# A change to a kernel

A Trainium2 kernel in Tile for eight cores. Each change is traced through the code before it is run; then its result is given, and at the end why.

## The inputs

From the reference program:

~~~python
kernel_name = 'mk_xattn_ffn_d2_seqx_r4_aa91db'
~~~

The reference program's inputs, by name, type and shape, before any split over the cores:

~~~text
x: bfloat16 [4, 512, 256]
ctx_1024: bfloat16 [4, 1024, 256]
L0_xattn_cos: bfloat16 [1024, 32]
L0_xattn_sin: bfloat16 [1024, 32]
L0_xattn_ln_lat_g: bfloat16 [256]
L0_xattn_ln_lat_b: bfloat16 [256]
L0_xattn_ln_ctx_g: bfloat16 [256]
L0_xattn_ln_ctx_b: bfloat16 [256]
L0_xattn_Wq: bfloat16 [256, 1024]
L0_xattn_Wkv: bfloat16 [256, 2048]
L0_xattn_Wo: bfloat16 [1024, 256]
L0_xattn_bo: bfloat16 [256]
L0_ffn_router_w: bfloat16 [8, 256]
L0_ffn_router_b: bfloat16 [8]
L0_ffn_expert_w: bfloat16 [8, 256, 256]
L0_ffn_expert_b: bfloat16 [8, 256]
L1_xattn_Wq: bfloat16 [256, 16, 64]
L1_xattn_bq: bfloat16 [16, 64]
L1_xattn_Wk: bfloat16 [256, 16, 64]
L1_xattn_bk: bfloat16 [16, 64]
L1_xattn_Wv: bfloat16 [256, 16, 64]
L1_xattn_bv: bfloat16 [16, 64]
L1_xattn_Wo: bfloat16 [16, 64, 256]
L1_xattn_bo: bfloat16 [256]
L1_ffn_Wq: bfloat16 [256, 512]
L1_ffn_Wk: bfloat16 [256, 512]
L1_ffn_Ws: bfloat16 [256, 40]
L1_ffn_Wd: bfloat16 [256, 40]
L1_ffn_Wv: bfloat16 [5, 256, 64]
L1_ffn_Wo: bfloat16 [5, 64, 256]
~~~

## The kernel

This version passes the check below. Parts that the changes do not touch are left out, as marked.

~~~python
import concourse.bass as bass
import concourse.tile as tile
from concourse import mybir
from concourse import replica_groups as RG
from concourse.masks import make_identity
BF = mybir.dt.bfloat16
F32 = mybir.dt.float32
U32 = mybir.dt.uint32
AF = mybir.ActivationFunctionType
ALU = mybir.AluOpType
AX = mybir.AxisListType
POOL = mybir.EngineType.Pool
EPS = 1e-5
# ... lines 14 to 33 left out
def kernel(tc, ins, outs):
    nc = tc.nc
    ins = {k: v[:] for k, v in ins.items()}
    PE, ACT, DVE, PL, SP = nc.tensor, nc.scalar, nc.vector, nc.gpsimd, nc.sync
    import contextlib
    from collections import deque
    I32 = mybir.dt.int32
    with contextlib.ExitStack() as es:
        W = es.enter_context(tc.sbuf_pool(name="w", bufs=1))
        R = es.enter_context(tc.sbuf_pool(name="r", bufs=3))
        ps = es.enter_context(tc.psum_pool(name="ps", bufs=2))
        es.enter_context(tc.manual_schedule())
        def wt(name, shape, dt=BF, tag=None):
            return W.tile(shape, dt, name=name, tag=tag or name, bufs=1)
        def pm(name, tag):
            return ps.tile([128, 512], F32, name=name, tag=tag, bufs=1)
        def pmb(name, tag):
            return ps.tile([128, 1024], BF, name=name, tag=tag, bufs=1)
        ctx = wt("ctx", [128, 4, 256])
        SP.dma_start(out=ctx[:], in_=ins["ctx_1024"][0].rearrange("(n p) d -> p n d", p=128))
        xin = wt("xin", [128, 2, 256])
        wkv0 = wt("wkv0", [128, 2, 2048], tag="A")
# ... lines 56 to 58 left out
        vrow, flat, r0 = {}, {}, 0
        for nm in ("L0_xattn_ln_ctx_g", "L0_xattn_ln_ctx_b", "L0_xattn_ln_lat_g", "L0_xattn_ln_lat_b", "L1_xattn_bq", "L1_xattn_bk", "L1_xattn_bv"):
            src = ins[nm]
# ... lines 62 to 75 left out
        SP.dma_start(out=cs[:, :, 2, :], in_=ins["L0_xattn_cos"].rearrange("(n p) d -> p n d", p=128))
        SP.dma_start(out=cs[:, :, 1, :], in_=ins["L0_xattn_sin"].rearrange("(n p) d -> p n d", p=128))
# ... lines 78 to 82 left out
        SP.dma_start(out=wkv0[:, :, 1024:1536], in_=kvsrc[:, :, 1024:1536])
        SP.dma_start(out=wkv0[:, :, 512:1024], in_=kvsrc[:, :, 512:1024])
        SP.dma_start(out=wq0[:, :, 512:1024], in_=q0src[:, :, 512:1024])
        SP.dma_start(out=wkv0[:, :, 1536:2048], in_=kvsrc[:, :, 1536:2048])
# ... lines 87 to 91 left out
        wv1 = load_w("wv1", ins["L1_xattn_Wv"].rearrange("d h k -> d (h k)"), 1024)
        ew = wt("ew", [128, 8, 2, 256], tag="B")
        SP.dma_start(out=ew[:], in_=ins["L0_ffn_expert_w"].rearrange("e (b p) d -> p e b d", p=128))
        wo0 = wt("wo0", [128, 8, 256])
        SP.dma_start(out=wo0[:], in_=ins["L0_xattn_Wo"].rearrange("(k p) f -> p k f", p=128))
        bo0 = wt("bo0", [1, 256])
        SP.dma_start(out=bo0[:], in_=ins["L0_xattn_bo"].unsqueeze(0))
        for nm in ("L1_xattn_bk", "L1_xattn_bq", "L1_xattn_bv"):
            vload(SP, nm)
        rw = wt("rw", [8, 256])
# ... lines 102 to 109 stand in the diff
        wkf = load_w("wkf", ins["L1_ffn_Wk"], 512)
        wsd = wt("wsd", [128, 2, 80])
        SP.dma_start(out=wsd[:, :, 0:40], in_=ins["L1_ffn_Ws"].rearrange("(k p) f -> p k f", p=128))
        SP.dma_start(out=wsd[:, :, 40:80], in_=ins["L1_ffn_Wd"].rearrange("(k p) f -> p k f", p=128))
# ... lines 114 to 118 left out
        SP.dma_start(out=wof[:, 0:2, :], in_=woflat[0:256, :].rearrange("(n p) f -> p n f", p=128))
        SP.dma_start(out=wof[0:64, 2, :], in_=woflat[256:320, :])
        late = {}
        def late_weights():
            late["wq1"] = a = wt("wq1", [128, 2, 1024], tag="wq")
            SP.dma_start(out=a[:], in_=ins["L1_xattn_Wq"].rearrange("(k p) h f -> p k (h f)", p=128))
            late["wo1"] = b = wt("wo1", [128, 8, 256], tag="wks")
# ... lines 126 to 136 stand in the diff
        PL.iota(iota8[:], pattern=[[1, 8]], base=0, channel_multiplier=0, allow_small_or_imprecise_dtypes=True)
# ... lines 138 to 144 stand in the diff
        k0r = [wt(f"k0r{g}", [128, 2, 512]) for g in range(4)]
        v0o = [wt(f"v0o{g}", [128, 4, 8, 65]) for g in range(2)]
        v0r = [wt(f"v0r{g}", [128, 4, 8, 65]) for g in range(2)]
        k1o = [wt(f"k1o{g}", [128, 2, 512]) for g in range(4)]
        k1r = [wt(f"k1r{g}", [128, 2, 512]) for g in range(4)]
        v1o = [wt(f"v1o{g}", [128, 4, 8, 65]) for g in range(2)]
        v1r = [wt(f"v1r{g}", [128, 4, 8, 65]) for g in range(2)]
        kfo = [wt(f"kfo{g}", [128, 4, 128]) for g in range(2)]
        kfr = [wt(f"kfr{g}", [128, 4, 128]) for g in range(2)]
        vfo = [wt(f"vfo{g}", [128, 8, 65]) for g in range(2)]
        vfr = [wt(f"vfr{g}", [128, 8, 65]) for g in range(2)]
# ... lines 156 to 163 left out
        def send(dst, src):
            s = cc.sems[sem_no[0]]
            sem_no[0] += 1
            for arm in tc.SwitchCoreId([POOL], n=128):
                cc.remote_dma(dst[:], src[:], remote_sem=s, **_route(arm, (arm.logical % 8) ^ 1))
            pending.append((dst, s))
        def recv(dst):
# ... lines 171 to 201 stand in the diff
                PE.transpose(p[:, k * 128:(k + 1) * 128], xn[:, k * 128:(k + 1) * 128], ident[:])
            return p
        def evac2(p):
            t = R.tile([128, 2, 128], BF, name="xnT", tag="xnT")
            DVE.tensor_copy(t[:], p[:, 0:256].rearrange("p (k t) -> p k t", k=2))
# ... lines 207 to 222 stand in the diff
        def swap_halves(hf, e0, e1):
            cols = slice(hf * 512, (hf + 1) * 512)
            for q, eng in ((0, e0), (1, e1)):
                for k in range(2):
# ... lines 227 to 229 left out
        swap_halves(0, ACT.copy, ACT.copy)
        PL.tensor_scalar(out=cs[:, :, 0, :], in0=cs[:, :, 1, :], scalar1=-1.0, scalar2=None, op0=ALU.mult)
        crep = wt("crep", [128, 4, 2, 4, 32])
        PL.tensor_copy(crep[:, :, 0], cs[:, :, 2, :].unsqueeze(2).to_broadcast([128, 4, 4, 32]))
# ... lines 234 to 240 stand in the diff
        DVE.tensor_scalar(out=ctxnT[:, 0, :], in0=pc[:, 0:512], scalar1=vcol("L0_xattn_ln_ctx_g", 0), scalar2=vcol("L0_xattn_ln_ctx_b", 0), op0=ALU.mult, op1=ALU.add)
        ACT.activation(out=ctxnT[:, 1, :], in_=pc[:, 512:1024], func=AF.Identity, scale=vcol("L0_xattn_ln_ctx_g", 1), bias=vcol("L0_xattn_ln_ctx_b", 1))
        ropeT = wt("ropeT", [128, 2, 512])
        pr = ps.tile([128, 2, 1024], BF, name="pr", tag="sc", bufs=2)
        for j in range(2):
            for i in range(4):
# ... lines 247 to 254 stand in the diff
            yield 1.05
            t1 = R.tile([128, 512], BF, name="t1", bufs=2)
# ... lines 257 to 263 stand in the diff
            for _ in g:
# ... lines 265 to 275 stand in the diff
            ln = R.tile([128, 256], BF, name="ln", tag="xn")
            DVE.tensor_scalar(out=ln[:], in0=xin[:, i, :], scalar1=xmv[:, i, 0:1], scalar2=rr[:, i:i + 1], op0=ALU.subtract, op1=ALU.mult)
            for k in range(2):
                PE.transpose(pl_[:, k, i * 128:(i + 1) * 128], ln[:, k * 128:(k + 1) * 128], ident[:])
        for k in range(2):
# ... lines 281 to 292 stand in the diff
                    PE.matmul(p[:, j * 256:(j + 1) * 256], wq0[:, k, pr_ * 128:(pr_ + 1) * 128], latT[:, k, :], start=(k == 0), stop=(k == 1))
            yield 0.53
            ACT.copy(q0[g][:], p[:].rearrange("p (j t) -> p j t", j=2))
        def v_task(dst, rem, lhs, w, off, hh, engs, bank):
            for i in range(4):
                p = pm("pv_", bank())
                for k in range(2):
                    PE.matmul(p[:], lhs[:, k, i * 128:(i + 1) * 128], w[:, k, off + hh * 512:off + (hh + 1) * 512], start=(k == 0), stop=(k == 1))
# ... lines 301 to 307 stand in the diff
                self.gen, self.lane, self.done, self.name = gen, lane, False, name
                tasks[name] = self
                lanes[lane].append(self)
        def step(lane):
            q = lanes[lane]
            while q:
                try:
                    return next(q[0].gen)
                except StopIteration:
                    q[0].done = True
                    q.popleft()
            return None
        def ensure(names):
            for nm in names:
                t = tasks[nm]
                n = 0
                while not t.done:
                    step(t.lane)
                    n += 1
                    assert n < 200, nm
        class Slot:
            def __init__(self, scores, cols, clip, pv, post, needs, needs_pv, rv=()):
                self.scores, self.cols, self.clip, self.pv, self.post = scores, cols, clip, pv, post
                self.needs, self.needs_pv, self.rv = needs, needs_pv, rv
                self.s = self.P = None
        def emit_scores(sl):
            ensure(sl.needs)
            sl.s = ps.tile([128, 2, 512], F32, name="s", tag="sc", bufs=2)
            sl.scores(sl.s)
        def emit_exp(sl):
            sl.P = R.tile([128, 2, 512], BF, name="P", tag="P", bufs=4)
            n = sl.cols
            ACT.activation(out=sl.P[:, :, 0:n], in_=sl.s[:, :, 0:n], func=AF.Exp, scale=0.125)
        def emit_clip(sl):
            if sl.clip:
                DVE.tensor_scalar(out=sl.P[:], in0=sl.P[:], scalar1=CLIP_LO, scalar2=CLIP_HI, op0=ALU.max, op1=ALU.min)
# ... lines 344 to 374 stand in the diff
            banks = {}
            left = {}
            out = []
            for pair, t, g in order:
                left[(pair // 2, t)] = left.get((pair // 2, t), 0) + 1
            for pair, t, g in order:
                def scores(s, pair=pair, t=t, g=g):
                    kt = (kr if g else ko)[pair // 2]
                    if g:
                        recv(kt)
                    for i in range(4):
                        for h in range(2):
                            rows = slice(64 * h, 64 * h + 64)
                            PE.matmul(s[:, h, i * 128:(i + 1) * 128], kt[rows, pair % 2, i * 128:(i + 1) * 128], q(pair, t)[rows], start=True, stop=True)
                def pv(P, pair=pair, t=t, g=g):
# ... lines 390 to 396 stand in the diff
                        recv(vt)
                    left[key] -= 1
                    for i in range(4):
                        for h in range(2):
                            PE.matmul(o[:, 2 * (pair % 2) + h, :], P[:, h, i * 128:(i + 1) * 128], vt[:, i, (pair % 4) * 2 + h, :], start=first and i == 0 and h == 0, stop=(g == 1 and i == 3), skip_group_check=True)
                def post(pair=pair, t=t):
                    key = (pair // 2, t)
                    if left[key] or (L, t, pair // 2) in normed:
                        return
                    normed.add((L, t, pair // 2))
                    o = banks[key]
                    rc = R.tile([128, 4], F32, name="rc")
                    DVE.reciprocal(out=rc[:], in_=o[:, :, 64])
                    DVE.tensor_tensor(out=on[L][t][:, 4 * (pair // 2):4 * (pair // 2) + 4, :], in0=o[:, :, 0:64], in1=rc[:].unsqueeze(2).to_broadcast([128, 4, 64]), op=ALU.mult)
                out.append(Slot(scores, 512, L == 0, pv, post, kneed(pair, t), vneed(pair)))
            return out
        ewT = wt("ewT", [128, 2, 8, 256])
# ... lines 414 to 420 stand in the diff
                            c = (k * 2 + j) * 256 + b * 128
# ... lines 422 to 428 stand in the diff
            DVE.tensor_copy(rwT[:], p[:, 0:16].rearrange("p (k e) -> p k e", k=2))
        def oproj(L, t, wo, bias, resid, tagT, tagO, res):
            oT = R.tile([128, 8, 128], BF, name="oT", tag="oT", bufs=2)
            po = None
            for g in range(4):
                while (L, t, g) not in normed:
                    yield 0.0
                p = pmb("oTp", tagT)
                for j in range(2):
                    pr_ = 2 * g + j
                    PE.transpose(p[:, j * 128:(j + 1) * 128], on[L][t][:, 2 * pr_:2 * pr_ + 2, :].rearrange("p h f -> p (h f)"), ident[:])
                yield 0.14
                DVE.tensor_copy(oT[:, 2 * g:2 * g + 2, :], p[:, 0:256].rearrange("p (k t) -> p k t", k=2))
                if tagO != tagT or g == 3:
                    if po is None:
                        po = pm("po", tagO)
                        PE.matmul(po[:, 0:256], ones[:], bias()[:], start=True, stop=False)
                    for k in (range(2 * g, 2 * g + 2) if tagO != tagT else range(8)):
                        PE.matmul(po[:, 0:256], oT[:, k, :], wo()[:, k, :], start=False, stop=(k == 7))
                    yield 0.3 if tagO != tagT else 1.2
            xo = R.tile([128, 256], F32, name="xo", tag="xres", bufs=4)
            DVE.tensor_tensor(out=xo[:], in0=po[:, 0:256], in1=resid(), op=ALU.add)
            res.append(xo)
        x1, x2, x3 = [[], []], [[], []], [[], []]
# ... lines 453 to 517 stand in the diff
            DVE.tensor_scalar(out=k1o[pr_ // 2][:, pr_ % 2, :], in0=p[:], scalar1=vcol("L1_xattn_bk", pr_), scalar2=None, op0=ALU.add)
            if pr_ % 2 == 1:
# ... lines 520 to 548 stand in the diff
            DVE.tensor_tensor(out=bo1v[:], in0=p[0:1, 0:256], in1=bo1[:], op=ALU.add)
        qf = {}
        mo = [wt(f"mo{t}", [128, 8, 5]) for t in range(2)]
        def top2(l, out, name):
# ... lines 553 to 558 left out
            DVE.tensor_tensor(out=E[:], in0=E[:], in1=tri[:].unsqueeze(1).to_broadcast([128, 8, 5, 5]), op=ALU.mult)
            DVE.tensor_tensor(out=G[:], in0=G[:], in1=E[:], op=ALU.add)
            rk = R.tile([128, 8, 5], F32, name=name + "rk", tag="rk")
            DVE.reduce_sum(out=rk[:], in_=G[:], axis=AX.X)
# ... lines 563 to 581 stand in the diff
            yield 0.95
            gl = R.tile([128, 2, 8, 5], F32, name="gl")
            DVE.tensor_copy(gl[:], pg[:, 0:80].rearrange("p (a h e) -> p a h e", a=2, e=5))
            ACT.copy(kfo[t][:], pk[:].rearrange("p (j t) -> p j t", j=4))
            send(kfr[t], kfo[t])
            xv = R.tile([128, 5, 64], BF, name="xv", bufs=2)
# ... lines 588 to 594 stand in the diff
            qf[t] = wt(f"qf{t}", [128, 4, 128], tag=f"q0_{t}")
            ACT.copy(qf[t][:], pq[:].rearrange("p (j t) -> p j t", j=4))
            mv_ = R.tile([128, 8, 5], F32, name="mv_")
            top2(gl[:, 0], mv_[:], nm + "v")
            DVE.tensor_scalar(out=sg[:], in0=sg[:], scalar1=1.0, scalar2=None, op0=ALU.add)
# ... lines 600 to 611 stand in the diff
            ACT.copy(vfo[t][:, :, 0:64], pvv[:].rearrange("p (h f) -> p h f", f=64))
# ... lines 613 to 657 stand in the diff
                    PE.matmul(p[0:n, b * 128:(b + 1) * 128], tmo[t][:, h].rearrange("p e f -> p (e f)")[:, b * 128:b * 128 + n], ident[:], start=(h == 0), stop=(h == 7))
# ... lines 659 to 665 stand in the diff
            DVE.tensor_tensor(out=yout[:, t, :], in0=po[:, 0:256], in1=x3[t][0][:], op=ALU.add)
            s = cc.sems[16 + t]
            for arm in tc.SwitchCoreId([POOL], n=128):
                cc.remote_dma(gat[:, arm.logical % 8, t, :], yout[:, t, :], remote_sem=s, **_route(arm, 0))
        def out_store(t):
            total = sum(_engines(r, 0) for r in range(8))
            for arm in tc.SwitchCoreId([POOL], n=128):
                if arm.logical % 8 == 0:
                    cc.wait_inc(cc.sems[16 + t], total, acquire=[gat[:, :, t, :]])
            SP.dma_start(out=outs[0].rearrange("b (h n p) f -> p (b h) n f", h=2, n=2)[:, :, t, :], in_=gat[:, :, t, :])
        act4 = [ACT.copy] * 4
        dve4 = [DVE.tensor_copy] * 4
        mix4 = [ACT.copy, DVE.tensor_copy] * 2
        run(q0_task(0))
# ... lines 680 to 688 stand in the diff
        for nm, g in [("v0_0", v0_task(0, act4)), ("k0_2", k0_task(2)), ("q0_1", q0_task(1)), ("k0_3", k0_task(3)),
# ... lines 690 to 698 stand in the diff
        order1 = []
        for t in range(2):
            for g_ in range(4):
                order1 += [(2 * g_, t, 0), (2 * g_ + 1, t, 0), (2 * g_, t, 1), (2 * g_ + 1, t, 1)]
        slots = attn_slots(0, order0, lambda p, t: q0[p // 2][:, p % 2, t * 128:(t + 1) * 128], k0o, k0r, v0o, v0r,
# ... lines 704 to 733 stand in the diff
~~~

## The check

Each version is built for the chip and then run in the instruction-level simulator with its race detector on. The run must end, and the outputs must be finite and agree with the reference within bounds. A version can fail by a data race, a semaphore race, a deadlock, NaN or inf, wrong values, a read of memory that it has not written, or a refusal by the build. The simulator fills memory that was never written with NaN and refuses most reads of bytes that still belong to an earlier tile. Tile gives a tile its slot at its first write; tiles of one tag take their slots in the order in which the code first writes them, while other ready work may be reordered; a deadlock over slots is found when the kernel is built.

## Change 1, to the kernel above

~~~diff
--- before.py
+++ after.py
@@ -102,8 +102,8 @@
         SP.dma_start(out=rw[:], in_=ins["L0_ffn_router_w"])
         rb = wt("rb", [1, 8])
         SP.dma_start(out=rb[:], in_=ins["L0_ffn_router_b"].unsqueeze(0))
-        eb = wt("eb", [1, 2048])
-        SP.dma_start(out=eb[:], in_=ins["L0_ffn_expert_b"].rearrange("e o -> (e o)").unsqueeze(0))
+        eb = wt("eb", [8, 256])
+        SP.dma_start(out=eb[:], in_=ins["L0_ffn_expert_b"])
         bo1 = wt("bo1", [1, 256])
         SP.dma_start(out=bo1[:], in_=ins["L1_xattn_bo"].unsqueeze(0))
         wqf = load_w("wqf", ins["L1_ffn_Wq"], 512)
@@ -126,11 +126,12 @@
             SP.dma_start(out=b[:], in_=ins["L1_xattn_Wo"].rearrange("(n a) k f -> (a k) n f", a=2))
         gat = wt("gat", [128, 8, 2, 256])
         ident = wt("ident", [128, 128])
+        DVE.memset(gat[:].bitcast(F32), 0.0)
+        epsc = wt("epsc", [128, 3], F32)
+        PL.memset(epsc[:, 0:1], EPS)
+        PL.memset(epsc[:, 1:2], EPS * EPS)
+        ACT.activation(out=epsc[:, 2:3], in_=epsc[:, 0:1], func=AF.Ln)
         make_identity(nc, ident[:])
-        DVE.memset(gat[:].bitcast(F32), 0.0)
-        warm = wt("warm", [128, 1], F32)
-        DVE.memset(warm[:], 0.0)
-        ACT.activation(out=warm[:], in_=warm[:], func=AF.Exp)
         ones = wt("ones", [1, 128])
         DVE.memset(ones[:], 1.0)
         iota8 = wt("iota8", [128, 8], F32)
@@ -138,7 +139,7 @@
         tri = wt("tri", [128, 5, 5])
         PL.memset(tri[:], 1.0)
         PL.affine_select(out=tri[:], in_=tri[:], compare_op=ALU.is_gt, fill=0.0, base=0, pattern=[[1, 5], [-1, 5]], channel_multiplier=0)
-        for i in range(9):
+        for i in range(14):
             wu = ps.tile([128, 2, 512], F32, name="wu", tag="sc", bufs=2)
             PE.matmul(wu[:, 0, :], gat[:, 0, 0, 0:128], gat[:, 1].rearrange("p n f -> p (n f)"), start=True, stop=True)
         k0o = [wt(f"k0o{g}", [128, 2, 512]) for g in range(4)]
@@ -171,31 +172,25 @@
             while any(d is dst for d, _ in pending):
                 d, s = pending.popleft()
                 cc.wait_inc(s, _engines(0, 1), acquire=[d[:]])
-        def rsqrt(vh, n, name):
-            y = R.tile([128, n], I32, name=name + "y", tag=f"ny{n}")
-            DVE.tensor_scalar(out=y[:], in0=vh.bitcast(I32), scalar1=1, scalar2=None, op0=ALU.logical_shift_right)
-            DVE.tensor_scalar(out=y[:], in0=y[:], scalar1=-1.0, scalar2=float(0x5F3759DF - 0x400000 - 2 ** 31), op0=ALU.mult, op1=ALU.add)
-            yf = y[:].bitcast(F32)
-            t = R.tile([128, n], F32, name=name + "t", tag=f"nt{n}")
-            for _ in range(3):
-                DVE.tensor_tensor(out=t[:], in0=yf, in1=yf, op=ALU.mult)
-                DVE.tensor_tensor(out=t[:], in0=t[:], in1=vh, op=ALU.mult)
-                DVE.scalar_tensor_tensor(out=yf, in0=t[:], scalar=1.5, in1=yf, op0=ALU.subtract, op1=ALU.mult)
-            return yf
+        def rsqrt(var, n, name, scale=1.0, eps=0):
+            y = R.tile([128, n], F32, name=name + "y", tag=f"ny{n}")
+            ACT.activation(out=y[:], in_=var, func=AF.Ln, scale=scale, bias=epsc[:, eps:eps + 1])
+            ACT.activation(out=y[:], in_=y[:], func=AF.Exp, scale=-0.5)
+            return y
         def stats(mv, src, n):
             for i in range(n):
                 st = R.tile([128, 6], F32, name="st", tag="st", bufs=4)
                 DVE.bn_stats(out=st[:], in_=src(i))
                 DVE.bn_aggr(out=mv[:, i, :], in_=st[:])
-        def ln_rows(src, name):
+        def ln_gen(src, name, res):
             mv = R.tile([128, 1, 2], F32, name=name + "mv", tag="mv1")
             stats(mv, lambda i: src, 1)
-            vh = R.tile([128, 1], F32, name=name + "vh", tag="vh1")
-            DVE.tensor_scalar(out=vh[:], in0=mv[:, :, 1], scalar1=EPS, scalar2=0.5, op0=ALU.add, op1=ALU.mult)
-            r = rsqrt(vh[:], 1, name)
+            yield 0
+            r = rsqrt(mv[:, :, 1], 1, name)
             xn = R.tile([128, 256], BF, name=name + "xn", tag="xn")
-            DVE.tensor_scalar(out=xn[:], in0=src, scalar1=mv[:, 0, 0:1], scalar2=r, op0=ALU.subtract, op1=ALU.mult)
-            return xn
+            DVE.tensor_scalar(out=xn[:], in0=src, scalar1=mv[:, 0, 0:1], scalar2=r[:, 0:1], op0=ALU.subtract, op1=ALU.mult)
+            res.append(xn)
+            yield 0
         def transpose2(xn, tag):
             p = pmb("pT", tag)
             for k in range(2):
@@ -207,16 +202,16 @@
             return t
         cmv = wt("cmv", [128, 4, 2], F32)
         stats(cmv, lambda i: ctx[:, i, :], 4)
-        cvh = wt("cvh", [128, 4], F32)
-        DVE.tensor_scalar(out=cvh[:], in0=cmv[:, :, 1], scalar1=EPS, scalar2=0.5, op0=ALU.add, op1=ALU.mult)
-        cr = rsqrt(cvh[:], 4, "c")
+        cr = rsqrt(cmv[:, :, 1], 4, "c")
+        xmv = wt("xmv", [128, 2, 2], F32)
+        stats(xmv, lambda i: xin[:, i, :], 2)
         ctxn = wt("ctxn", [128, 4, 256], tag="cn")
         for i in range(4):
             DVE.tensor_scalar(out=ctxn[:, i, :], in0=ctx[:, i, :], scalar1=cmv[:, i, 0:1], scalar2=cr[:, i:i + 1], op0=ALU.subtract, op1=ALU.mult)
         vc = wt("vc", [128, 32], F32)
         def vcol(nm, k):
             return vc[:, vrow[nm] + k:vrow[nm] + k + 1]
-        pv = pmb("pv", "mb")
+        pv = pmb("pv", "m1")
         PE.transpose(pv[:, 0:8], vec[0:8, :], ident[0:8, 0:8])
         ACT.copy(vc[:, 0:8], pv[:, 0:8])
         wks = wt("wks", [128, 2, 1024], tag="wks")
@@ -234,7 +229,7 @@
         for a in range(2):
             PL.tensor_copy(crep[:, :, 1, 2 * a:2 * a + 2, :], cs[:, :, 0:2, :])
         ctxnT = wt("ctxnT", [128, 2, 512])
-        pc = pmb("pc", "mc")
+        pc = pmb("pc", "m0")
         for k in range(2):
             for i in range(4):
                 PE.transpose(pc[:, k * 512 + i * 128:k * 512 + (i + 1) * 128], ctxn[:, i, k * 128:(k + 1) * 128], ident[:])
@@ -247,8 +242,8 @@
                 PE.transpose(pr[:, j, i * 128:(i + 1) * 128], crep[:, i, j].rearrange("p q f -> p (q f)"), ident[:])
         ACT.copy(ropeT[:], pr[:, :, 0:512])
         def k0_task(pr_, mov=False):
-            pa = pm("pka", "mc")
-            pb = pm("pkb", "mb")
+            pa = pm("pka", "m0")
+            pb = pm("pkb", "m1")
             for p_, w_ in ((pa, wkv0), (pb, wks)):
                 for k in range(2):
                     PE.matmul(p_[:], w_[:, k, pr_ * 128:(pr_ + 1) * 128], ctxnT[:, k, :], start=(k == 0), stop=(k == 1))
@@ -257,7 +252,7 @@
             t2 = R.tile([128, 512], BF, name="t2", bufs=2)
             DVE.tensor_tensor(out=t1[:], in0=pa[:], in1=ropeT[:, 0, :], op=ALU.mult)
             DVE.tensor_tensor(out=t2[:], in0=pb[:], in1=ropeT[:, 1, :], op=ALU.mult)
-            DVE.tensor_tensor(out=k0o[pr_ // 2][:, pr_ % 2, :], in0=t1[:], in1=t2[:], op=ALU.add)
+            (DVE if pr_ < 2 else PL).tensor_tensor(out=k0o[pr_ // 2][:, pr_ % 2, :], in0=t1[:], in1=t2[:], op=ALU.add)
             if pr_ % 2 == 1:
                 send(k0r[pr_ // 2], k0o[pr_ // 2])
         def run(g):
@@ -265,11 +260,7 @@
                 pass
         g0 = k0_task(0)
         next(g0)
-        xmv = wt("xmv", [128, 2, 2], F32)
-        stats(xmv, lambda i: xin[:, i, :], 2)
-        xvh = wt("xvh", [128, 2], F32)
-        DVE.tensor_scalar(out=xvh[:], in0=xmv[:, :, 1], scalar1=0.5 * (1.0 + EPS), scalar2=0.5 * EPS * EPS, op0=ALU.mult, op1=ALU.add)
-        rr = rsqrt(xvh[:], 2, "x")
+        rr = rsqrt(xmv[:, :, 1], 2, "x", scale=1.0 + EPS, eps=1)
         latT = wt("latT", [128, 2, 256])
         pl_ = ps.tile([128, 2, 1024], BF, name="pl", tag="sc", bufs=2)
         for i in range(2):
@@ -281,12 +272,8 @@
             ACT.activation(out=latT[:, k, :], in_=pl_[:, k, 0:256], func=AF.Identity, scale=vcol("L0_xattn_ln_lat_g", k), bias=vcol("L0_xattn_ln_lat_b", k))
         run(g0)
         q0 = [wt(f"q0_{g}", [128, 2, 256]) for g in range(4)]
-        alt = [0]
-        def nb():
-            alt[0] ^= 1
-            return "mb" if alt[0] else "mc"
         def q0_task(g):
-            p = pm("pq0", nb())
+            p = pm("pq0", "m2")
             for j in range(2):
                 pr_ = 2 * g + j
                 for k in range(2):
@@ -301,7 +288,7 @@
                 yield 0.53
                 engs[i](dst[hh][:, i, :, 0:64], p[:].rearrange("p (h f) -> p h f", f=64))
             send(rem[hh], dst[hh])
-        lanes = {"chain": deque(), "bulk": deque()}
+        lanes = {"chain": deque(), "bulk": deque(), "bulk2": deque()}
         tasks = {}
         class Task:
             def __init__(self, name, gen, lane):
@@ -344,31 +331,36 @@
         def pipeline(slots, events, budget):
             N = len(slots)
             acc = 0.0
+            rrl = [0]
             emit_scores(slots[0])
             for n in range(N + 2):
                 for f in events.get(n, ()):
                     f()
-                if n + 1 < N:
+                early = n + 1 < N and all(tasks[nm].done for nm in slots[n + 1].needs)
+                if early:
                     emit_scores(slots[n + 1])
                 if n < N:
                     emit_exp(slots[n])
+                if n >= 2 and slots[n - 2].post:
+                    slots[n - 2].post()
                 if 1 <= n <= N:
                     emit_clip(slots[n - 1])
-                if n >= 2 and slots[n - 2].post:
-                    slots[n - 2].post()
                 acc = min(acc + budget(n), 1.0)
-                c = step("chain")
-                acc -= c or 0
+                if acc > -0.5:
+                    acc -= step("chain") or 0
                 if 1 <= n <= N:
                     ensure(slots[n - 1].needs_pv)
                     slots[n - 1].pv(slots[n - 1].P)
-                c = step("chain")
-                acc -= c or 0
-                while acc > 0:
-                    c = step("bulk")
-                    if c is None:
-                        break
-                    acc -= c
+                if n + 1 < N and not early:
+                    emit_scores(slots[n + 1])
+                if acc > -0.2:
+                    acc -= step("chain") or 0
+                idle = 0
+                while acc > 0 and idle < 2:
+                    rrl[0] ^= 1
+                    c = step("bulk2" if rrl[0] else "bulk")
+                    idle = idle + 1 if c is None else 0
+                    acc -= c or 0
         on = [[wt(f"on{L}_{t}", [128, 16, 64]) for t in range(2)] for L in range(2)]
         normed = set()
         def attn_slots(L, order, q, ko, kr, vo, vr, kneed, vneed):
@@ -390,7 +382,7 @@
                     key = (pair // 2, t)
                     first = key not in banks
                     if first:
-                        banks[key] = ps.tile([128, 4, 65], F32, name="o", tag="o", bufs=2)
+                        banks[key] = ps.tile([128, 4, 65], F32, name="o", tag="o", bufs=1)
                     o = banks[key]
                     vt = (vr if g else vo)[pair // 4]
                     if g:
@@ -414,7 +406,7 @@
         rwT = wt("rwT", [128, 2, 8])
         def moe_w_task():
             for e2 in range(4):
-                p = pmb("pe", "mb")
+                p = pmb("pe", "m2")
                 for k in range(2):
                     for j in range(2):
                         for b in range(2):
@@ -422,7 +414,7 @@
                             PE.transpose(p[:, c:c + 128], ew[:, 2 * e2 + j, b, k * 128:(k + 1) * 128], ident[:])
                 yield 0.53
                 (ACT.copy if e2 % 2 else DVE.tensor_copy)(ewT[:, :, 2 * e2:2 * e2 + 2, :], p[:].rearrange("p (k j o) -> p k j o", k=2, j=2))
-            p = pmb("prw", "mb")
+            p = pmb("prw", "m2")
             for k in range(2):
                 PE.transpose(p[:, k * 8:(k + 1) * 8], rw[:, k * 128:(k + 1) * 128], ident[0:8, 0:8])
             yield 0.1
@@ -453,65 +445,83 @@
         def moe(t):
             nm = f"m{t}"
             x1_ = x1[t][0]
-            xn = ln_rows(x1_[:], nm)
-            yield 0
-            yield 0
-            p = transpose2(xn, "mc")
+            xr = []
+            yield from ln_gen(x1_[:], nm, xr)
+            p = transpose2(xr[0], "m0")
             yield 0.14
             xT = evac2(p)
-            pl = pm(nm + "pl", "mc")
+            yield 0
+            pl = pm(nm + "pl", "m1")
             PE.matmul(pl[:, 0:8], ones[:], rb[:], start=True, stop=False)
             for k in range(2):
                 PE.matmul(pl[:, 0:8], xT[:, k, :], rwT[:, k, :], start=False, stop=(k == 1))
-            yield 0.2
+            def expert(e2, tag):
+                p = pm(nm + "pe", tag)
+                for k in range(2):
+                    PE.matmul(p[:], xT[:, k, :], ewT[:, k, 2 * e2:2 * e2 + 2, :].rearrange("p e o -> p (e o)"), start=(k == 0), stop=(k == 1))
+                return p
+            acc = R.tile([128, 256], F32, name=nm + "acc", tag="xres", bufs=4)
+            def select(e2, p):
+                for j in range(2):
+                    e = 2 * e2 + j
+                    DVE.scalar_tensor_tensor(out=acc[:], in0=p[:, j * 256:(j + 1) * 256], scalar=cw[:, e:e + 1], in1=(x1_ if e == 0 else acc)[:], op0=ALU.mult, op1=ALU.add)
+            pa = expert(0, "m0")
+            yield 0.6
             lg = R.tile([128, 8], F32, name="lg")
             DVE.tensor_copy(lg[:], pl[:, 0:8])
-            def expert(e2):
-                p = pm(nm + "pe", "mc")
-                PE.matmul(p[:], ones[:], eb[:, e2 * 512:(e2 + 1) * 512], start=True, stop=False)
-                for k in range(2):
-                    PE.matmul(p[:], xT[:, k, :], ewT[:, k, 2 * e2:2 * e2 + 2, :].rearrange("p e o -> p (e o)"), start=False, stop=(k == 1))
-                return p
-            p = expert(0)
             mx = R.tile([128, 8], F32, name="mx")
             DVE.max(out=mx[:], in_=lg[:])
+            nm_ = R.tile([128, 1], F32, name="nm")
+            DVE.tensor_scalar(out=nm_[:], in0=mx[:, 0:1], scalar1=-1.0, scalar2=None, op0=ALU.mult)
             ix = R.tile([128, 8], U32, name="ix")
             DVE.max_index(out=ix[:], in_max=mx[:], in_values=lg[:])
-            nm_ = R.tile([128, 1], F32, name="nm")
-            DVE.tensor_scalar(out=nm_[:], in0=mx[:, 0:1], scalar1=-1.0, scalar2=None, op0=ALU.mult)
             ixf = R.tile([128, 1], F32, name="ixf")
             DVE.tensor_copy(ixf[:], ix[:, 0:1])
+            pb = expert(1, "m1")
+            yield 0.53
             ex = R.tile([128, 8], F32, name="ex")
             sm = R.tile([128, 1], F32, name="sm")
             ACT.activation(out=ex[:], in_=lg[:], func=AF.Exp, bias=nm_[:], accum_out=sm[:])
-            yield 0.8
             cw = R.tile([128, 8], F32, name="cw")
             DVE.reciprocal(out=sm[:], in_=sm[:])
             DVE.tensor_scalar(out=cw[:], in0=iota8[:], scalar1=ixf[:], scalar2=sm[:], op0=ALU.is_equal, op1=ALU.mult)
-            acc = R.tile([128, 256], F32, name=nm + "acc", tag="xres", bufs=4)
-            for e2 in range(4):
-                if e2:
-                    p = expert(e2)
-                    yield 0.8
-                for j in range(2):
-                    e = 2 * e2 + j
-                    DVE.scalar_tensor_tensor(out=acc[:], in0=p[:, j * 256:(j + 1) * 256], scalar=cw[:, e:e + 1], in1=(x1_ if e == 0 else acc)[:], op0=ALU.mult, op1=ALU.add)
-            x2[t].append(acc)
+            cwb = R.tile([128, 8], BF, name="cwb")
+            DVE.tensor_copy(cwb[:], cw[:])
+            select(0, pa)
+            yield 0
+            pt = pmb(nm + "cwT", "m0")
+            PE.transpose(pt[0:8, 0:128], cwb[:], ident[:])
+            select(1, pb)
+            yield 0.07
+            cwT = R.tile([8, 128], BF, name="cwT")
+            DVE.tensor_copy(cwT[:], pt[0:8, 0:128])
+            pb = expert(2, "m1")
+            yield 0.53
+            pa = expert(3, "m0")
+            select(2, pb)
+            yield 0.53
+            pb = pm(nm + "eb", "m1")
+            PE.matmul(pb[:, 0:256], cwT[:], eb[:], start=True, stop=True)
+            select(3, pa)
+            yield 0.15
+            x2_ = R.tile([128, 256], F32, name=nm + "x2", tag="xres", bufs=4)
+            DVE.tensor_tensor(out=x2_[:], in0=pb[:, 0:256], in1=acc[:], op=ALU.add)
+            x2[t].append(x2_)
         ctxT = {}
         def ctxT_task():
             ctxT["t"] = wt("ctxT", [128, 2, 512], tag="cn")
-            p = pmb("pct", "mb")
+            p = pmb("pct", "m2")
             for k in range(2):
                 for i in range(4):
                     PE.transpose(p[:, k * 512 + i * 128:k * 512 + (i + 1) * 128], ctx[:, i, k * 128:(k + 1) * 128], ident[:])
             yield 0.53
             DVE.tensor_copy(ctxT["t"][:], p[:].rearrange("p (k s) -> p k s", k=2))
-            p = pmb("pvl", "mb")
+            p = pmb("pvl", "m2")
             PE.transpose(p[:, 0:24], vecl[:], ident[0:24, 0:24])
             yield 0.1
             DVE.tensor_copy(vc[:, 8:32], p[:, 0:24])
         def k1_task(pr_):
-            p = pm("pk1", "mb")
+            p = pm("pk1", "m2")
             for k in range(2):
                 PE.matmul(p[:], wk1[:, k, pr_ * 128:(pr_ + 1) * 128], ctxT["t"][:, k, :], start=(k == 0), stop=(k == 1))
             yield 0.53
@@ -520,29 +530,35 @@
                 send(k1r[pr_ // 2], k1o[pr_ // 2])
         q1 = [wt(f"q1_{t}", [128, 8, 128]) for t in range(2)]
         def q1_gen(t):
-            xn = ln_rows(x2[t][0][:], f"l1{t}")
-            yield 0
-            yield 0
-            p = transpose2(xn, "mc")
+            xr = []
+            yield from ln_gen(x2[t][0][:], f"l1{t}", xr)
+            p = transpose2(xr[0], "m0")
             yield 0.14
             xT = evac2(p)
-            for g in range(2):
-                p = pm("pq1", "mc")
-                for j in range(4):
-                    pr_ = 4 * g + j
-                    for k in range(2):
-                        PE.matmul(p[:, j * 128:(j + 1) * 128], late["wq1"][:, k, pr_ * 128:(pr_ + 1) * 128], xT[:, k, :], start=(k == 0), stop=(k == 1))
-                yield 0.53
-                DVE.tensor_tensor(out=q1[t][:, 4 * g:4 * g + 4, :], in0=p[:].rearrange("p (j t) -> p j t", j=4), in1=vc[:, vrow["L1_xattn_bq"] + 4 * g:vrow["L1_xattn_bq"] + 4 * g + 4].unsqueeze(2).to_broadcast([128, 4, 128]), op=ALU.add)
+            yield 0
+            ps_ = [None, None]
+            for g in range(3):
+                if g < 2:
+                    p = ps_[g] = pm("pq1", f"m{g}")
+                    for j in range(4):
+                        pr_ = 4 * g + j
+                        for k in range(2):
+                            PE.matmul(p[:, j * 128:(j + 1) * 128], late["wq1"][:, k, pr_ * 128:(pr_ + 1) * 128], xT[:, k, :], start=(k == 0), stop=(k == 1))
+                if g > 0:
+                    p = ps_[g - 1]
+                    h = g - 1
+                    DVE.tensor_tensor(out=q1[t][:, 4 * h:4 * h + 4, :], in0=p[:].rearrange("p (j t) -> p j t", j=4), in1=vc[:, vrow["L1_xattn_bq"] + 4 * h:vrow["L1_xattn_bq"] + 4 * h + 4].unsqueeze(2).to_broadcast([128, 4, 128]), op=ALU.add)
+                if g < 2:
+                    yield 0.53
         def chain0(t):
-            yield from oproj(0, t, lambda: wo0, lambda: bo0, lambda: xin[:, t, :], "mc", "mc", x1[t])
+            yield from oproj(0, t, lambda: wo0, lambda: bo0, lambda: xin[:, t, :], "m0", "m0", x1[t])
             yield from moe(t)
             yield from q1_gen(t)
         bo1v = wt("bo1v", [1, 256])
         def bias1_task():
             bvb = wt("bvb", [128, 8])
             DVE.tensor_copy(bvb[:], vc[:, vrow["L1_xattn_bv"]:vrow["L1_xattn_bv"] + 8])
-            p = pm("pbo", "mb")
+            p = pm("pbo", "m2")
             for k in range(8):
                 PE.matmul(p[0:1, 0:256], bvb[:, k:k + 1], late["wo1"][:, k, :], start=(k == 0), stop=(k == 7))
             yield 1.05
@@ -563,19 +579,20 @@
             DVE.tensor_scalar(out=out, in0=rk[:], scalar1=1.5, scalar2=None, op0=ALU.is_lt)
         def ffn_gen(t, tb):
             nm = f"f{t}"
-            xn = ln_rows(x3[t][0][:], nm)
-            yield 0
-            yield 0
-            p = transpose2(xn, "mc")
+            xr = []
+            yield from ln_gen(x3[t][0][:], nm, xr)
+            p = transpose2(xr[0], "m0")
             yield 0.14
             xT = evac2(p)
-            pk = pm(nm + "pk", tb)
+            if t == 0:
+                yield 0
+            pg = pm(nm + "pg", "m0")
+            for k in range(2):
+                PE.matmul(pg[:, 0:80], xT[:, k, :], wsd[:, k, :], start=(k == 0), stop=(k == 1))
+            pk = pm(nm + "pk", "m1")
             for j in range(4):
                 for k in range(2):
                     PE.matmul(pk[:, j * 128:(j + 1) * 128], wkf[:, k, j * 128:(j + 1) * 128], xT[:, k, :], start=(k == 0), stop=(k == 1))
-            pg = pm(nm + "pg", "mc")
-            for k in range(2):
-                PE.matmul(pg[:, 0:80], xT[:, k, :], wsd[:, k, :], start=(k == 0), stop=(k == 1))
             px = pg[:, 128:448]
             for k in range(2):
                 PE.matmul(px, xT[:, k, :], wvf[:, k].rearrange("p e f -> p (e f)"), start=(k == 0), stop=(k == 1))
@@ -588,7 +605,7 @@
             ACT.copy(xv[:], px.rearrange("p (e f) -> p e f", e=5))
             sg = R.tile([128, 8, 5], F32, name="sg")
             ACT.activation(out=sg[:], in_=gl[:, 0], func=AF.Exp, scale=-1.0)
-            pq = pm(nm + "pq", tb)
+            pq = pm(nm + "pq", "m1")
             for j in range(4):
                 for k in range(2):
                     PE.matmul(pq[:, j * 128:(j + 1) * 128], wqf[:, k, j * 128:(j + 1) * 128], xT[:, k, :], start=(k == 0), stop=(k == 1))
@@ -600,12 +617,17 @@
             DVE.reciprocal(out=sg[:], in_=sg[:])
             wv = R.tile([128, 8, 5], BF, name="wv")
             DVE.tensor_tensor(out=wv[:], in0=sg[:], in1=mv_[:], op=ALU.mult)
+            wvf_ = R.tile([128, 8, 5], F32, name="wvf_", tag="rk")
+            if t == 1:
+                DVE.tensor_tensor(out=wvf_[:], in0=sg[:], in1=mv_[:], op=ALU.mult)
             yield 0.53
             tmp = R.tile([128, 5, 8, 64], BF, name="tmpv", bufs=1)
-            for e in (4, 0, 1, 2, 3):
+            for h in range(8 if t == 1 else 0):
+                ACT.mul(tmp[:, 3, h, :], xv[:, 3, :], wvf_[:, h, 3:4])
+            for e in ((4, 0, 1, 2) if t == 1 else (4, 0, 1, 2, 3)):
                 (PL if e == 4 else DVE).tensor_tensor(out=tmp[:, e], in0=xv[:, e, :].unsqueeze(1).to_broadcast([128, 8, 64]), in1=wv[:, :, e].unsqueeze(2).to_broadcast([128, 8, 64]), op=ALU.mult)
             yield 0
-            pvv = pm(nm + "pvv", "mc")
+            pvv = pm(nm + "pvv", "m0")
             for e in range(5):
                 PE.matmul(pvv[:], ident[:], tmp[:, e].rearrange("p h f -> p (h f)"), start=(e == 0), stop=(e == 4))
             yield 1.3
@@ -613,45 +635,53 @@
             send(vfr[t], vfo[t])
             top2(gl[:, 1], mo[t][:], nm + "o")
         def chain1(t, tagO, tb):
-            yield from oproj(1, t, lambda: late["wo1"], lambda: bo1v, lambda: x2[t][0][:], "mc", tagO, x3[t])
+            yield from oproj(1, t, lambda: late["wo1"], lambda: bo1v, lambda: x2[t][0][:], "m0", tagO, x3[t])
             yield from ffn_gen(t, tb)
         tmo = {}
         fbank = {}
-        def ffn_slot(pair, t, kh):
+        def ffn_slot(units):
             def scores(s):
-                recv(kfr[kh])
-                for i, kt in enumerate((kfo[kh], kfr[kh])):
+                for u, (pair, t, kh) in enumerate(units):
+                    recv(kfr[kh])
+                    for i, kt in enumerate((kfo[kh], kfr[kh])):
+                        for h in range(2):
+                            rows = slice(64 * h, 64 * h + 64)
+                            c = (2 * u + i) * 128
+                            PE.matmul(s[:, h, c:c + 128], kt[rows, pair, :], qf[t][rows, pair, :], start=True, stop=True)
+            def bank(pair, t):
+                key = t if pair < 3 else 2
+                return key, (2 * pair if pair < 3 else 2 * t)
+            def pv(P):
+                for u, (pair, t, kh) in enumerate(units):
+                    key, c = bank(pair, t)
+                    first = key not in fbank
+                    if first:
+                        fbank[key] = ps.tile([128, 6, 65], F32, name=f"fo{key}", tag=("o", "m2", "m1")[key], bufs=1)
+                    o = fbank[key]
+                    recv(vfr[kh])
+                    for i, vt in enumerate((vfo[kh], vfr[kh])):
+                        for h in range(2):
+                            b = (2 * u + i) * 128
+                            PE.matmul(o[:, c + h, :], P[:, h, b:b + 128], vt[:, 2 * pair + h, :], start=first and i == 0 and h == 0, stop=(kh == 1 and i == 1), skip_group_check=True)
+            def post():
+                for pair, t, kh in units:
+                    if kh == 0:
+                        continue
+                    if t not in tmo:
+                        tmo[t] = wt(f"tmo{t}", [128, 8, 5, 64], tag="AB"[t])
+                    key, c = bank(pair, t)
+                    o = fbank[key]
+                    rc = R.tile([128, 2], F32, name="rcf")
+                    DVE.reciprocal(out=rc[:], in_=o[:, c:c + 2, 64])
+                    nf = R.tile([128, 2, 64], BF, name="nf")
+                    DVE.tensor_tensor(out=nf[:], in0=o[:, c:c + 2, 0:64], in1=rc[:].unsqueeze(2).to_broadcast([128, 2, 64]), op=ALU.mult)
                     for h in range(2):
-                        rows = slice(64 * h, 64 * h + 64)
-                        PE.matmul(s[:, h, i * 128:(i + 1) * 128], kt[rows, pair, :], qf[t][rows, pair, :], start=True, stop=True)
-            def pv(P):
-                key = t if pair < 3 else 2
-                first = key not in fbank
-                if first:
-                    fbank[key] = ps.tile([128, 6, 65], F32, name="fo", tag="o", bufs=2) if key < 2 else ps.tile([128, 6, 65], F32, name="fo3", tag="mb", bufs=1)
-                o = fbank[key]
-                c = 2 * pair if pair < 3 else 2 * t
-                recv(vfr[kh])
-                for i, vt in enumerate((vfo[kh], vfr[kh])):
-                    for h in range(2):
-                        PE.matmul(o[:, c + h, :], P[:, h, i * 128:(i + 1) * 128], vt[:, 2 * pair + h, :], start=first and i == 0 and h == 0, stop=(kh == 1 and i == 1), skip_group_check=True)
-            def post():
-                if kh == 0:
-                    return
-                if t not in tmo:
-                    tmo[t] = wt(f"tmo{t}", [128, 8, 5, 64], tag="AB"[t])
-                o = fbank[t if pair < 3 else 2]
-                c = 2 * pair if pair < 3 else 2 * t
-                rc = R.tile([128, 2], F32, name="rcf")
-                DVE.reciprocal(out=rc[:], in_=o[:, c:c + 2, 64])
-                mr = R.tile([128, 2, 5], F32, name="mr")
-                DVE.tensor_tensor(out=mr[:], in0=mo[t][:, 2 * pair:2 * pair + 2, :], in1=rc[:].unsqueeze(2).to_broadcast([128, 2, 5]), op=ALU.mult)
-                for h in range(2):
-                    DVE.tensor_tensor(out=tmo[t][:, 2 * pair + h], in0=o[:, c + h, 0:64].unsqueeze(1).to_broadcast([128, 5, 64]), in1=mr[:, h, :].unsqueeze(2).to_broadcast([128, 5, 64]), op=ALU.mult)
-            return Slot(scores, 256, False, pv, post, [f"chain1_{kh}", f"chain1_{t}"], [])
+                        (PL if pair == 0 else DVE).tensor_tensor(out=tmo[t][:, 2 * pair + h], in0=nf[:, h, :].unsqueeze(1).to_broadcast([128, 5, 64]), in1=mo[t][:, 2 * pair + h, :].unsqueeze(2).to_broadcast([128, 5, 64]), op=ALU.mult)
+            need = [f"chain1_{kh}" for _, _, kh in units] + [f"chain1_{t}" for _, t, _ in units]
+            return Slot(scores, 256 * len(units), False, pv, post, need, [])
         yout = wt("yout", [128, 2, 256])
         def ffn_out(t):
-            p = pm("pcT", "mc")
+            p = pm("pcT", "m0")
             for b in range(3):
                 n = 128 if b < 2 else 64
                 for h in range(8):
@@ -659,7 +689,7 @@
             cT = R.tile([128, 3, 128], BF, name="cT")
             ACT.copy(cT[:, 0:2, :], p[:, 0:256].rearrange("p (b t) -> p b t", b=2))
             DVE.tensor_copy(cT[0:64, 2, :], p[0:64, 256:384])
-            po = pm("pfo", "mc")
+            po = pm("pfo", "m0" if t == 0 else "o")
             for b in range(3):
                 n = 128 if b < 2 else 64
                 PE.matmul(po[:, 0:256], cT[0:n, b, :], wof[0:n, b, :], start=(b == 0), stop=(b == 2))
@@ -680,9 +710,9 @@
         run(k0_task(1))
         swap_halves(1, PL.tensor_copy, PL.tensor_copy)
         def v0_task(hh, engs):
-            return v_task(v0o, v0r, ctxnT, wkv0, 1024, hh, engs, nb)
+            return v_task(v0o, v0r, ctxnT, wkv0, 1024, hh, engs, lambda: "m2")
         def v1_task(hh, engs):
-            return v_task(v1o, v1r, ctxT["t"], wv1, 0, hh, engs, lambda: "mb")
+            return v_task(v1o, v1r, ctxT["t"], wv1, 0, hh, engs, lambda: "m2")
         def late_task():
             late_weights()
             yield 0
@@ -690,9 +720,9 @@
                       ("k0_4", k0_task(4)), ("q0_2", q0_task(2)), ("v0_1", v0_task(1, act4)), ("k0_5", k0_task(5)),
                       ("k0_6", k0_task(6)), ("q0_3", q0_task(3)), ("k0_7", k0_task(7)), ("late", late_task()),
                       ("ctxT", ctxT_task()), ("moew", moe_w_task())]:
-            Task(nm, g, "bulk")
+            Task(nm, g, "bulk" if nm.startswith("k0") else "bulk2")
         tasks["k0_0"] = tasks["k0_1"] = tasks["q0_0"] = Done = type("D", (), {"done": True})
-        order0 = [(0, 0, 0), (1, 0, 0), (0, 1, 0), (1, 1, 0), (0, 0, 1), (1, 0, 1), (0, 1, 1), (1, 1, 1)]
+        order0 = [(0, 0, 0), (1, 0, 0), (0, 0, 1), (1, 0, 1), (0, 1, 0), (1, 1, 0), (0, 1, 1), (1, 1, 1)]
         for t in range(2):
             for g_ in range(1, 4):
                 order0 += [(2 * g_, t, 0), (2 * g_ + 1, t, 0), (2 * g_, t, 1), (2 * g_ + 1, t, 1)]
@@ -704,30 +734,30 @@
                            lambda p, t: [f"k0_{p | 1}", f"q0_{p // 2}"], lambda p: [f"v0_{p // 4}"])
         slots += attn_slots(1, order1, lambda p, t: q1[t][:, p, :], k1o, k1r, v1o, v1r,
                             lambda p, t: [f"k1_{p | 1}", f"chain0_{t}"], lambda p: [f"v1_{p // 4}"])
-        slots += [ffn_slot(p, 0, 0) for p in range(3)]
-        nA = len(slots)
-        slots += [ffn_slot(3, 0, 0)] + [ffn_slot(p, 1, 0) for p in range(4)]
-        slots += [ffn_slot(p, 0, 1) for p in range(4)] + [ffn_slot(p, 1, 1) for p in range(4)]
+        units = [(p, 0, 0) for p in range(4)] + [(p, 1, 0) for p in range(4)] + [(p, 0, 1) for p in range(4)] + [(p, 1, 1) for p in range(4)]
+        slots += [ffn_slot(units[0:2]), ffn_slot(units[2:3])]
+        slots += [ffn_slot(units[i:i + 2]) for i in range(3, 16, 2)]
         def at_L0B():
             Task("chain0_0", chain0(0), "chain")
             for p in range(4):
-                Task(f"k1_{p}", k1_task(p), "bulk")
-            Task("bias1", bias1_task(), "bulk")
+                Task(f"k1_{p}", k1_task(p), "bulk2")
+            Task("bias1", bias1_task(), "bulk2")
         def add_v1_0():
-            Task("v1_0", v1_task(0, mix4), "bulk")
+            Task("v1_0", v1_task(0, mix4), "bulk2")
         def at_L1A():
             Task("chain0_1", chain0(1), "chain")
             for p in range(4, 8):
-                Task(f"k1_{p}", k1_task(p), "bulk")
-            Task("v1_1", v1_task(1, mix4), "bulk")
+                Task(f"k1_{p}", k1_task(p), "bulk2")
+            Task("v1_1", v1_task(1, mix4), "bulk2")
         def at_L1B():
-            Task("chain1_0", chain1(0, "mc", "mc"), "chain")
-            Task("chain1_1", chain1(1, "mb", "mb"), "chain")
-        def flushA():
-            ensure(["chain1_0"])
-        events = {17: [lambda: ensure(["late"]), at_L0B], 20: [lambda: ensure(["ctxT"]), add_v1_0], 26: [at_L1A], 46: [at_L1B]}
-        pipeline(slots, events, lambda n: 0.9 if n < 20 else 0.55)
-        for t in range(2):
-            ffn_out(t)
-        for t in range(2):
-            out_store(t)
+            Task("chain1_0", chain1(0, "m0", "m0"), "chain")
+            Task("chain1_1", chain1(1, "m1", "m1"), "chain")
+        def fo(t):
+            def g():
+                ffn_out(t)
+                yield 0
+            Task(f"ffo{t}", g(), "chain")
+        events = {1: [lambda: ensure(["v0_0", "k0_3"])], 17: [lambda: ensure(["k0_7", "late"]), at_L0B], 20: [lambda: ensure(["ctxT"]), add_v1_0], 26: [at_L1A], 46: [at_L1B], 73: [lambda: fo(0)], 75: [lambda: fo(1)]}
+        pipeline(slots, events, lambda n: 0.75 if n < 20 else 0.6)
+        out_store(0)
+        out_store(1)
~~~

### Trace

1. The hunks in order.
- `eb` goes from [1, 2048] to [8, 256].
- `epsc` [128, 3] replaces `warm`; the `gat` memset moves up; the `wu` loop goes from 9 to 14.
- `rsqrt` becomes Ln then Exp on ACT; `ln_rows` becomes `ln_gen`; the `xmv` stats move up.
- PSUM tags `mb`/`mc` become `m0`/`m1`/`m2`; `o` goes to bufs=1; some adds and multiplies move to PL.
- A lane `bulk2` is added; `pipeline` moves `post` ahead of the clip, emits some scores late and gates the chain steps.
- `moe` is rewritten with the bias through `cwT` and `eb`, and adds an `xres` tile.
- `q1_gen` and `ffn_gen` are restaged; ffn slots take one or two units; `fbank` tags are `o`, `m2`, `m1`.
- `order0` is regrouped; events and `ffn_out` placement change, with entries at 73 and 75.

2. PSUM space. `sc` is [128, 2, 512] F32, 4 KiB, two banks times two bufs: 4. `o` is 1, and `m0`, `m1`, `m2` are 3. The sum is 8 banks, which the Trainium skill's PSUM page gives as the size.

3. `rsqrt`. exp(-0.5 ln(var + EPS)) equals the removed value, since the old code took `vh` as half of var + EPS. For `x`, scale 1 + EPS and bias `epsc[:, 1:2]` = EPS² repeat the old constants. Both columns are set by `PL.memset` ahead of the first use. `y` is [128, n], so `cr[:, i:i + 1]` and `r[:, 0:1]` are legal.

4. One `o` bank. `order0` now puts (0,0,0), (1,0,0), (0,0,1), (1,0,1) at slots 0 to 3. `pv` of slot 3 is emitted at n=4, and `post` of slot 3 at n=5, ahead of `pv` of slot 4, also at n=5. The read therefore precedes the next tile's first write. Slots 32 to 63 group in fours the same way. The first ffn `pv` (slot 64) is at n=65, after `post` of slot 63. Closed by `slots[n - 2].post()`, which stands ahead of `pv` in each round.

5. Could `k0` and the chain overlap in `m0`/`m1`? Event 17 runs `ensure(["k0_7", "late"])` before `at_L0B` creates `chain0_0`, so no k0 generator remains open. Other bulk work uses `m2` only, in one FIFO lane.

6. Could `moe(0)` read `ewT` before `moew` writes it? Only budget orders these. Event 1 finishes `v0_0` and `k0_3` without charge. From acc = -0.08 at n=1: q0_1 and k0_4 at n=2, q0_2 and k0_5 at n=4, v0_1 at n=6, k0_6 at n=7, k0_7 at n=9, q0_3 at n=11, `late` and `ctxT` at n=12, `moew` from n=13 to n=16. `oproj` group 3 waits for `post(19)` at n=21, and `pl` comes about n=24. `moew` is emitted first. `late` (n=12) also follows the `k0_7` matmuls (n=9) that read `wks`.

7. `moe` banks. `pT` is in m0 and copied by `evac2`; `pl` in m1 is copied to `lg` before `expert(1)`; `pa` is consumed by `select(0, pa)` before `pt`; `cwT` is copied before `expert(3)`; `select(2, pb)` precedes the `eb` matmul. `cwT` [8, 128] against `eb` [8, 256] contracts over 8 partitions. The one-hot weight row times the expert bias equals the former bias inside the scaled product, apart from bf16 rounding of the weight.

8. `xres`, four slots: x1_0, acc_0, x2_0, x1_1, acc_1, x2_1, x3_0, x3_1. At x3_0, x2_0 and x2_1 are live; acc_0, x1_1 and acc_1 have had their last reads, so at most two slots are occupied. With a free-pool allocator a slot is available; strict rotation would give x3_0 the slot of x2_0, which the same instruction reads. The printed lines do not fix that, so this stays a possibility only.

9. New PL operands: `epsc`, `t1`, `t2`, `k0o`, `nf`, `mo`, `tmo` are all SBUF. The PSUM reads stay on DVE, which meets the Trainium skill's rule that GpSimd cannot access PSUM.

10. `ffn_gen` banks. `pk` in m1 is copied to `kfo` before `pq`; `pg` in m0 gives `gl` and `xv` before `pvv`. `fbank` key 2 takes `m1` at `pv` of slot 66, after `ensure` of `chain1_1`. Score columns reach (2·1 + 1)·128 + 128 = 512, the tile's width.

11. Events against the loop. `order0` has 8 + 2·3·4 = 32 entries and `order1` has 2·4·4 = 32. The ffn part is `units[0:2]`, `units[2:3]`, and `range(3, 16, 2)` = 3, 5, 7, 9, 11, 13, 15, which is seven. So there are 9 ffn slots, indices 64 to 72, and N = 73. The loop is `for n in range(N + 2):`, whose last n is 74.

12. Which event keys are reached? 1, 17, 20, 26, 46 and 73 are. At n=73 `fo(0)` adds `ffo0`. Its data is ready: unit 11, (3,0,1), lies in slot 70, posted at n=72. The key 75 is not reached, because `events.get(n, ())` is never asked for 75. Unit 15 is in slot 72, posted at n=74, so 75 would have been the first round after it, but that round does not exist.

13. Is `ffo1` emitted elsewhere? The removed lines were `for t in range(2): ffn_out(t)`. After `pipeline(...)` only `out_store(0)` and `out_store(1)` stand, with no drain of the chain lane and no `ensure(["ffo1"])`. Thus `ffn_out(1)` is never traced: `yout[:, 1, :]` is never written, and no remote DMA carries `cc.sems[17]`.

14. What does `out_store(1)` do? On the core with `arm.logical % 8 == 0` it runs `cc.wait_inc(cc.sems[16 + t], total, acquire=[gat[:, :, t, :]])` with t=1. The sums inside `_engines` are left out, but `total` adds the increments of eight senders, and none sends. The wait cannot be met. The zeros from `DVE.memset(gat...)` would be stored only behind that wait.

15. Weighing. The missing `ffn_out(1)` holds on every schedule and needs no unseen value beyond a positive `total`. The `xres` question depends on the allocator and would also stall. The rest closed. The forecast is that core 0 will wait for ever on semaphore 17 for the second half of the output, unless the build finds the unmet wait first, which is the same class.

Verdict before the run: it deadlocks (chance of passing: 4 in 100).

### Result

The version deadlocked.

~~~text
concourse.bass_interp.DeadlockException: Deadlock detected!
 Core 0 deadlocked waiting for Sem97 (barrier_Pool_Activation_PE_DVE_SP_release), sem=0 is_ge 1 in instruction I-9741
 Core 0 deadlocked waiting for Sem97 (barrier_Pool_Activation_PE_DVE_SP_release), sem=0 is_ge 1 in instruction I-9743
~~~

## Trying a fix

Steps 11 to 14 of the trace found this fault: key 75 lies past the last `n` of 74, so `ffo1` never sends on `cc.sems[17]`. The message names only core 0, whose engines wait at Sem97, the barrier release: the unmet count behind `out_store(1)` likely keeps one engine from arriving.

~~~diff
--- before.py
+++ after.py
@@ -758,6 +758,7 @@
                 yield 0
             Task(f"ffo{t}", g(), "chain")
-        events = {1: [lambda: ensure(["v0_0", "k0_3"])], 17: [lambda: ensure(["k0_7", "late"]), at_L0B], 20: [lambda: ensure(["ctxT"]), add_v1_0], 26: [at_L1A], 46: [at_L1B], 73: [lambda: fo(0)], 75: [lambda: fo(1)]}
+        events = {1: [lambda: ensure(["v0_0", "k0_3"])], 17: [lambda: ensure(["k0_7", "late"]), at_L0B], 20: [lambda: ensure(["ctxT"]), add_v1_0], 26: [at_L1A], 46: [at_L1B], 73: [lambda: fo(0)], 74: [lambda: fo(1)]}
         pipeline(slots, events, lambda n: 0.75 if n < 20 else 0.6)
+        ensure(["ffo0", "ffo1"])
         out_store(0)
         out_store(1)
~~~

At n=74 the event only creates `ffo1`; its body runs at a chain step, after `post` of slot 72 has written the last heads of `tmo[1]`. The `ensure` emits either task if the budget gate left it. The bank `o` was last read by `post` of slot 69, so `pfo` may take it. What remains is a fault the deadlock hid, such as output values outside the bounds or a race in the newly traced sends. Chance of passing: 87 in 100.

The patched version passed the check.

The pass confirms that the untraced `ffn_out(1)` was the fault, and the patch cures it; it was not run on a chip. It gives up nothing of the change: key 75 named a round that did not exist. By the budget, both tasks already finish inside `pipeline`, so the added `ensure` finds them done and serves only as a guard. No run tested the new key or the `ensure` alone.

## Why change 1 failed

The printed loop gives the rule: an entry of `events` acts only if its key lies in `range(N + 2)`. Before the change, `for t in range(2): ffn_out(t)` stood after `pipeline` and depended on neither slot count nor budget.

Here `wait_inc` itself holds no engine. The later SP store that reads `gat[:, :, 1, :]` waits for the count.

A chip would hang as well (not run): the Trainium skill's hang guide lists unsatisfiable semaphore waits as a cause.

The trace in hindsight. The forecast of the trace was right, and steps 11 to 14 decided it. The rounds that step 6 gives for the bulk work, from `q0_1` to `moew`, are false, though the order it concludes stands. When a task ends, `step` goes straight on to the next task of the lane, so the `ensure` of event 1 also runs the first pieces of `q0_1` and `k0_4` without charge. Recounted, the `k0_7` matmuls come at n = 7, `late` at n = 10, and `moew` runs from n = 11 to n = 14, still ahead of `pl`. Step 14 leaned on the left-out body of `_engines`, needing only a positive total. Step 8 left open whether `xres` rotation could stall `x3_0`; the patched version keeps those lines, so the result settles that doubt for the check.

To carry over. When a call moves from straight-line code into a table of events keyed by loop index, compute the loop's last index and confirm that every key is reached, above all for a call that sends what a later wait counts.
